# A change to a kernel

A Trainium2 kernel in Tile for eight cores. Each change is traced through the code before it is run; then its result is given, and at the end why.

## The inputs

From the reference program:

~~~python
kernel_name = 'mk_vit_tower_d1_tok_img768_r4_4aaa94'
~~~

The reference program's inputs, by name, type and shape, before any split over the cores:

~~~text
x: bfloat16 [64, 3, 224, 224]
L0_tok_W: bfloat16 [768, 192]
L0_tok_b: bfloat16 [192]
L0_tok_pos_table: bfloat16 [197, 192]
L0_tok_class_token: bfloat16 [1, 1, 192]
L0_attn_qkv_w: bfloat16 [576, 192]
L0_attn_qkv_b: bfloat16 [576]
L0_attn_proj_w: bfloat16 [192, 192]
L0_attn_proj_b: bfloat16 [192]
L0_ffn_w_router: bfloat16 [8, 192]
L0_ffn_expert_bias: bfloat16 [8]
L0_ffn_Wg: bfloat16 [8, 384, 192]
L0_ffn_Wu: bfloat16 [8, 384, 192]
L0_ffn_Wd: bfloat16 [8, 192, 384]
L0_ffn_sg: bfloat16 [384, 192]
L0_ffn_su: bfloat16 [384, 192]
L0_ffn_sd: bfloat16 [192, 384]
~~~

## The kernel

This version passes the check below.

~~~python
import concourse.bass as bass
import concourse.tile as tile
from concourse import mybir
from concourse.masks import make_identity
from concourse.kernels.custom_comms.mesh import tile_mesh_allgather_device
BF = mybir.dt.bfloat16
FH = mybir.dt.float16
F32 = mybir.dt.float32
I32 = mybir.dt.int32
ACTF = mybir.ActivationFunctionType
OP = mybir.AluOpType
AX = mybir.AxisListType
NB = 8
NP = 4
T = 128
S0 = 70
N = 198
NT = 197
N2 = 2 * N
D = 192
NH = 12
NE = 8
F = 384
THR = 4.52e-5
GROUPS = [[0,1],[2],[3]]
LAG = 1
FILL = 0
ENGS = {mybir.EngineType.PE, mybir.EngineType.Activation}
U32 = mybir.dt.uint32
def input_shard_spec():
    return {"x": (("core_a", "core_b", "hbm"), None, None, None)}
def kernel(tc, ins, outs):
    nc = tc.nc
    out = outs[0]
    cols = [0.0]
    def mm(o, lhsT, rhs, start, stop):
        cols[0] += lhsT.shape[0] / 128 * o.free_size()
        nc.tensor.matmul(o, lhsT, rhs, start=start, stop=stop)
    def tr(o, i, idn):
        cols[0] += i.shape[0] / 128 * idn.shape[-1]
        nc.tensor.transpose(o, i, idn)
    x = ins["x"]
    W = ins["L0_tok_W"]
    qkv_w = ins["L0_attn_qkv_w"]
    qkv_b = ins["L0_attn_qkv_b"]
    proj_w = ins["L0_attn_proj_w"]
    proj_b = ins["L0_attn_proj_b"]
    with (
        tc.tile_pool(name="const", bufs=1) as cp,
        tc.tile_pool(name="big", bufs=1) as big,
        tc.tile_pool(name="work", bufs=2) as wk,
        tc.tile_pool(name="work3", bufs=3) as wk3,
        tc.tile_pool(name="work4", bufs=5) as wk4,
        tc.tile_pool(name="dram", bufs=1, space=bass.MemoryType.DRAM) as dp,
        tc.tile_pool(name="pw", bufs=7, space=bass.MemoryType.PSUM) as pw,
        tc.tile_pool(name="po", bufs=1, space=bass.MemoryType.PSUM) as po,
    ):
        dwt = cp.tile([128, 512], BF, name="dwt")
        nc.vector.memset(dwt[:], 0.0)
        wemb = cp.tile([112, 16, D], BF, name="wemb")
        xts = []
        for p in range(NP):
            xt = big.tile([112, 32 + 3136], BF, name="xt", tag=f"xt{p % 2}")
            nc.vector.memset(xt[:, 0:16], 0.0)
            nc.vector.memset(xt[:, 16 + 3136 :], 0.0)
            xts.append(xt)
        def load_x(p, eng):
            for s in range(2):
                for c in range(3):
                    q0 = 64 * s + 16 * c
                    eng.dma_start(
                        xts[p][q0 : q0 + 16, 16 : 16 + 3136].rearrange("p (h w) -> p h w", w=224),
                        x[2 * p + s, c].rearrange("(h p) w -> p h w", p=16),
                    )
        for s in range(2):
            nc.scalar.dma_start(
                wemb[64 * s : 64 * s + 48, :, :],
                W.rearrange("(p w) d -> p w d", w=16),
            )
        load_x(0, nc.sync)
        pos = cp.tile([T, 2, D], BF, name="pos")
        bb = cp.tile([T, 2, D], BF, name="bb")
        nc.vector.memset(pos[:, 1, :], 0.0)
        wq = cp.tile([96, 6, D], BF, name="wq")
        nc.gpsimd.dma_start(wq[:], qkv_w.rearrange("(a p) c -> p a c", p=96))
        for t in range(2):
            nr = T - t
            nc.scalar.dma_start(pos[0:nr, t, :], ins["L0_tok_pos_table"][S0 * t : S0 * t + nr, :])
            nc.scalar.dma_start(bb[:, t, :], ins["L0_tok_b"][:].partition_broadcast(T))
        nc.scalar.dma_start(bb[0:1, 0, :], ins["L0_tok_class_token"][0])
        wqk0 = cp.tile([128, 768], BF, name="wqk0")
        wqk1 = cp.tile([128, 768], BF, name="wqk1")
        wv0 = cp.tile([128, D], BF, name="wv0")
        wv1 = cp.tile([128, D], BF, name="wv1")
        wp0 = cp.tile([128, D], BF, name="wp0")
        wp1 = cp.tile([128, D], BF, name="wp1")
        wr0 = cp.tile([128, NE], BF, name="wr0")
        wr1 = cp.tile([128, NE], BF, name="wr1")
        for z in (wqk0, wqk1):
            nc.vector.memset(z[:], 0.0)
        for z in (wv1, wp1, wr1):
            nc.vector.memset(z[0:64, :], 0.0)
        for qk in range(2):
            nc.scalar.dma_start(
                wqk1[0:1, qk * 384 : (qk + 1) * 384].rearrange("o (h e) -> o h e", e=32)[:, :, 0:16],
                qkv_b[qk * D : (qk + 1) * D].rearrange("(o h d) -> o h d", o=1, d=16),
            )
        nc.scalar.dma_start(wv1[0:1, :], qkv_b[2 * D : 3 * D].rearrange("(o d) -> o d", o=1))
        load_x(1, nc.sync)
        wp = cp.tile([96, 2, D], BF, name="wp")
        nc.gpsimd.dma_start(wp[:], proj_w.rearrange("(a p) c -> p a c", p=96))
        nc.gpsimd.dma_start(wp1[0:1, :], proj_b[:].rearrange("(o d) -> o d", o=1))
        wr = cp.tile([NE, D], BF, name="wr")
        nc.gpsimd.dma_start(wr[:], ins["L0_ffn_w_router"][:, :])
        ebias = cp.tile([T, NE], BF, name="ebias")
        nc.gpsimd.dma_start(ebias[:], ins["L0_ffn_expert_bias"][:].partition_broadcast(T))
        ident = cp.tile([128, 128], FH, name="ident")
        make_identity(nc, ident[:])
        identb = cp.tile([128, 128], BF, name="identb")
        make_identity(nc, identb[:])
        posb = cp.tile([T, 2, D], F32, name="posb")
        nc.vector.tensor_tensor(posb[:], pos[:], bb[:], OP.add)
        def w_transpose(ap, d0, d1, pad):
            k = ap.shape[0]
            ps = pw.tile([128, 2, 512], BF, name="ptr", tag="pw")
            tr(ps[:, 0, 0:k], ap[:, 0:128], identb[0:k, 0:k])
            tr(ps[64:128, 1, 0:k], ap[:, 128:192], identb[0:k, 0:k])
            s0, s1 = ps[:, 0, 0:k], ps[64:128, 1, 0:k]
            if pad:
                d0 = d0.rearrange("p (h e) -> p h e", e=32)[:, :, 0:16]
                d1 = d1.rearrange("p (h e) -> p h e", e=32)[:, :, 0:16]
                s0 = s0.rearrange("p (h d) -> p h d", d=16)
                s1 = s1.rearrange("p (h d) -> p h d", d=16)
            nc.scalar.copy(d0, s0)
            nc.vector.tensor_copy(d1, s1)
        for a in range(4):
            w_transpose(wq[:, a, :], wqk0[:, 192 * a : 192 * a + 192], wqk1[64:128, 192 * a : 192 * a + 192], True)
        for a in range(2):
            w_transpose(wq[:, 4 + a, :], wv0[:, 96 * a : 96 * a + 96], wv1[64:128, 96 * a : 96 * a + 96], False)
        kick = pw.tile([T, 512], F32, name="kick", tag="pw")
        for i in range(10):
            mm(kick[:], dwt[:, 0:128], dwt[:], start=True, stop=True)
        kout = cp.tile([1, 2], F32, name="kout")
        nc.vector.tensor_copy(kout[:], kick[0:1, 0:2])
        def late_weights():
            for a in range(2):
                w_transpose(wp[:, a, :], wp0[:, 96 * a : 96 * a + 96], wp1[64:128, 96 * a : 96 * a + 96], False)
            w_transpose(wr[:], wr0[:, :], wr1[64:128, :], False)
            yield
        wgT = big.tile([128, NE + 1, 2, F], BF, name="wgT")
        wuT = big.tile([128, NE + 1, 2, F], BF, name="wuT")
        wdT = big.tile([128, NE + 1, 3, D], BF, name="wdT")
        for e in [NE] + list(range(NE)):
            if e == 0:
                load_x(2, nc.sync)
            if e == 6:
                load_x(3, nc.sync)
            g_src = ins["L0_ffn_Wg"][e] if e < NE else ins["L0_ffn_sg"]
            u_src = ins["L0_ffn_Wu"][e] if e < NE else ins["L0_ffn_su"]
            d_src = ins["L0_ffn_Wd"][e] if e < NE else ins["L0_ffn_sd"]
            for c, lo in ((0, 0), (1, 64)):
                nc.sync.dma_start_transpose(wgT[:, e, c, :], g_src[:, lo : lo + 128])
                nc.sync.dma_start_transpose(wuT[:, e, c, :], u_src[:, lo : lo + 128])
            nc.sync.dma_start_transpose(wdT[:, e, :, :], d_src[:, :])
        h = big.tile([T, 2 * NB, D], F32, name="h")
        vaug = big.tile([T, NB, 2, NH, 17], FH, name="vaug")
        nc.vector.memset(vaug[:], 1.0)
        dup = 2 * T - N
        vmask = cp.tile([T, 2], F32, name="vmask")
        nc.gpsimd.memset(vmask[:], 1.0)
        nc.gpsimd.affine_select(
            out=vmask[:, 1:2], in_=vmask[:, 1:2], compare_op=OP.is_ge, fill=0.0,
            base=-dup, pattern=[[0, 1]], channel_multiplier=1,
        )
        nc.gpsimd.affine_select(
            out=vmask[:, 1:2], in_=vmask[:, 1:2], compare_op=OP.not_equal, fill=0.0,
            base=-(T - 1), pattern=[[0, 1]], channel_multiplier=1,
        )
        for b in range(NB):
            nc.gpsimd.tensor_scalar(vaug[:, b, 1, :, 16], vaug[:, b, 1, :, 16], vmask[:, 1:2], None, OP.mult)
        aug = []
        for i in range(5):
            a = big.tile([128, N2 if i == 0 else N], FH, name=f"aug{i}")
            nc.gpsimd.memset(a[0:64, :], 0.0)
            nc.gpsimd.memset(a[0:1, :], 1.0)
            aug.append(a)
        spads = []
        for i in range(2):
            a = big.tile([T, 2, NH, 32], FH, name=f"spad{i}")
            nc.gpsimd.memset(a[:], 0.0)
            spads.append(a)
        kmul = cp.tile([128, 1], F32, name="kmul")
        kadd = cp.tile([128, 1], F32, name="kadd")
        nc.gpsimd.memset(kmul[:], 1.0)
        nc.gpsimd.memset(kadd[:], 0.0)
        for j in range(4):
            for z, fv in ((kmul, 0.0), (kadd, 1.0)):
                nc.gpsimd.affine_select(
                    out=z[:], in_=z[:], compare_op=OP.not_equal, fill=fv,
                    base=-16 - 32 * j, pattern=[[0, 1]], channel_multiplier=1,
                )
        mhalf = cp.tile([T, 4], F32, name="mhalf")
        nc.gpsimd.memset(mhalf[:], -0.5)
        tri = cp.tile([T, T], BF, name="tri")
        nc.gpsimd.memset(tri[:], 1.0)
        nc.gpsimd.affine_select(
            out=tri[:], in_=tri[:], compare_op=OP.is_ge, fill=0.0,
            base=-1, pattern=[[1, T]], channel_multiplier=-1,
        )
        ones = cp.tile([T, T], BF, name="ones")
        nc.gpsimd.memset(ones[:], 1.0)
        iota = cp.tile([T, T], BF, name="iota")
        nc.gpsimd.iota(iota[:], [[1, T]], base=0, channel_multiplier=0, allow_small_or_imprecise_dtypes=True)
        rev = cp.tile([T, NE], F32, name="rev")
        nc.gpsimd.iota(rev[:], [[-1, NE]], base=NE, channel_multiplier=0, allow_small_or_imprecise_dtypes=True)
        GR = []
        G_OF = {}
        for gi, pairs in enumerate(GROUPS):
            nt = 4 * len(pairs)
            nblk = (2 * NT * 2 * len(pairs) + NE * (T - 1)) // T
            g = dict(pairs=pairs, nt=nt, nblk=nblk)
            g["oh"] = big.tile([T, nt, 2, NE], F32, name=f"oh{gi}")
            g["msk"] = big.tile([T, nt + 1, NE], BF, name=f"msk{gi}")
            nc.gpsimd.memset(g["msk"][:, nt, :], 0.0)
            g["w"] = big.tile([T, nt, 2], F32, name=f"wt{gi}")
            val = big.tile([T, nt, 2], F32, name=f"val{gi}")
            nc.gpsimd.iota(val[:, :, 0], [[0, nt]], base=0, channel_multiplier=1, allow_small_or_imprecise_dtypes=True)
            nc.gpsimd.iota(val[:, :, 1], [[1, nt]], base=0, channel_multiplier=0, allow_small_or_imprecise_dtypes=True)
            nc.gpsimd.tensor_tensor(
                val[:].rearrange("p (s t) k -> p s t k", t=2), val[:].rearrange("p (s t) k -> p s t k", t=2),
                vmask[:].unsqueeze(1).unsqueeze(3).to_broadcast([T, nt // 2, 2, 2]), OP.mult,
            )
            g["val"] = val
            g["xd"] = dp.tile([nt * T, D], FH, name=f"xd{gi}")
            g["ys"] = dp.tile([nblk * T, D], BF, name=f"ys{gi}")
            GR.append(g)
            for i, p in enumerate(pairs):
                G_OF[p] = (g, 4 * i)
        xg1s = []
        for i in range(3):
            a = big.tile([128, 2 * T], FH, name=f"xg1_{i}")
            nc.gpsimd.memset(a[0:64, :], 0.0)
            xg1s.append(a)
        def rsqrt(dst, src, n):
            xm = wk3.tile([T, n], F32, name="xm", tag="xm")
            tmp = wk3.tile([T, n], F32, name="tmp", tag="tmp")
            nc.vector.tensor_scalar(xm[:], src, 1e-24, None, OP.max)
            nc.vector.tensor_scalar(
                tmp[:].bitcast(I32), xm[:].bitcast(I32), 1, None, OP.logical_shift_right
            )
            nc.vector.tensor_scalar(
                dst.bitcast(I32), tmp[:].bitcast(I32), -1.0, float(0x5F3759DF), OP.mult, OP.add
            )
            for _ in range(2):
                nc.vector.tensor_tensor(tmp[:], dst, dst, OP.mult)
                nc.vector.scalar_tensor_tensor(tmp[:], tmp[:], -0.5, xm[:], OP.mult, OP.mult)
                nc.vector.scalar_tensor_tensor(dst, tmp[:], 1.5, dst, OP.add, OP.mult)
        def ln_stats(b):
            st = wk3.tile([T, 2, 6], F32, name="st", tag="st")
            mv = wk3.tile([T, 2, 2], F32, name="mv", tag="mv")
            for t in range(2):
                nc.vector.bn_stats(st[:, t, :], h[:, 2 * b + t, :])
                nc.vector.bn_aggr(mv[:, t, :], st[:, t, :])
            rs = wk3.tile([T, 2], F32, name="rs", tag="rs")
            nc.gpsimd.tensor_scalar(rs[:], mv[:, :, 1], 1e-5, None, OP.add)
            nc.gpsimd.tensor_tensor(rs[:], rs[:], mhalf[:, 0:2], OP.pow)
            return b, mv, rs
        def ln_apply(args, dst):
            b, mv, rs = args
            nb = wk3.tile([T, 2], F32, name="nb", tag="nb")
            nc.vector.scalar_tensor_tensor(nb[:], mv[:, :, 0], -1.0, rs[:], OP.mult, OP.mult)
            for t in range(2):
                nc.scalar.activation(
                    dst[:, t, :], h[:, 2 * b + t, :], ACTF.Identity, scale=rs[:, t : t + 1], bias=nb[:, t : t + 1]
                )
        def transpose_pair(srcs, dst0, dst1):
            ps = pw.tile([128, 2, 2, 256], FH, name="ptr", tag="pw")
            for s in range(2):
                for t in range(2):
                    o = S0 * t
                    tr(ps[:, 0, s, o : o + T], srcs[s][:, t, 0:128], ident[0:T, 0:T])
                    tr(ps[64:128, 1, s, o : o + T], srcs[s][:, t, 128:192], ident[0:T, 0:T])
            nc.vector.tensor_copy(dst0[:].rearrange("p (s n) -> p s n", s=2), ps[:, 0, :, 0:N])
            nc.scalar.copy(dst1[64:128, :].rearrange("p (s n) -> p s n", s=2), ps[64:128, 1, :, 0:N])
        def transpose_img(src, dst0, dst1):
            ps = pw.tile([128, 2, 256], FH, name="ptr", tag="pw")
            for t in range(2):
                o = S0 * t
                tr(ps[:, 0, o : o + T], src[:, t, 0:128], ident[0:T, 0:T])
                tr(ps[64:128, 1, o : o + T], src[:, t, 128:192], ident[0:T, 0:T])
            nc.vector.tensor_copy(dst0, ps[:, 0, 0:N])
            nc.scalar.copy(dst1, ps[64:128, 1, 0:N])
        def tok_mm(ps_ap, l0, l1, o, r0, r1):
            mm(ps_ap, l0[:, o : o + T], r0, start=True, stop=False)
            mm(ps_ap, l1[:, o : o + T], r1, start=False, stop=True)
        def attn_out(o_ps, dst):
            rl = wk3.tile([T, 2, NH], F32, name="rl", tag="rl")
            nc.vector.reciprocal(rl[:], o_ps[:, :, :, 16])
            nc.vector.tensor_tensor(
                dst[:].rearrange("p t (h d) -> p t h d", d=16), o_ps[:, :, :, 0:16],
                rl[:].unsqueeze(3).to_broadcast([T, 2, NH, 16]), OP.mult,
            )
        def av(o_ps, E, u, b):
            for hh in range(2):
                hd = 2 * u + hh
                for i in range(2):
                    for t in range(2):
                        c = t * N + S0 * i
                        mm(
                            o_ps[:, i, hd, :], E[:, hh, c : c + T], vaug[:, b, t, hd, :],
                            start=(t == 0), stop=(t == 1),
                        )
        PS = [dict() for _ in range(NP)]
        x2T = {}
        def pre(p):
            xt = xts[p]
            st = PS[p]
            pse = [pw.tile([T, 2, 256], F32, name="pemb", tag="pw") for _ in range(2)]
            for t in range(2):
                for w in range(16):
                    for s in range(2):
                        st_ = S0 * 16 * t + w
                        mm(
                            pse[s][:, t, 0:D],
                            xt[64 * s : 64 * s + 48, st_ : st_ + (T - 1) * 16 + 1 : 16],
                            wemb[64 * s : 64 * s + 48, w, :],
                            start=(w == 0), stop=(w == 15),
                        )
                    if w == 7:
                        yield
                if t == 0:
                    yield
            lns = []
            for s in range(2):
                b = 2 * p + s
                nc.vector.tensor_tensor(h[:, 2 * b : 2 * b + 2, :], pse[s][:, :, 0:D], posb[:], OP.add)
                lns.append(ln_stats(b))
            yield
            yield
            xn = []
            for s in range(2):
                xb = wk.tile([T, 2, D], FH, name="xb", tag=f"xb{s}")
                ln_apply(lns[s], xb)
                xn.append(xb)
            yield
            yield
            hT0 = wk.tile([128, N2], FH, name="hT0", tag="hT0")
            hT1 = aug[0]
            transpose_pair(xn, hT0, hT1)
            yield
            qk = wk.tile([128, 6, N2], FH, name="qk", tag="qk")
            st["qk"] = qk
            for m in (0, 3, 1, 4, 2, 5):
                ps = pw.tile([128, 512], F32, name="pqk", tag="pw")
                mm(ps[:, 0:N2], wqk0[:, 128 * m : 128 * m + 128], hT0[:], start=True, stop=False)
                mm(ps[:, 0:N2], wqk1[:, 128 * m : 128 * m + 128], hT1[:], start=False, stop=True)
                nc.scalar.copy(qk[:, m, :], ps[:, 0:N2])
                if m >= 3:
                    yield
            for s in range(2):
                b = 2 * p + s
                ps = pw.tile([T, 2, 256], F32, name="pv", tag="pw")
                for t in range(2):
                    tok_mm(ps[:, t, 0:D], hT0, hT1, s * N + S0 * t, wv0[:], wv1[:])
                for t in range(2):
                    nc.scalar.activation(
                        vaug[:, b, t, :, 0:16], ps[:, t, 0:D].rearrange("p (h d) -> p h d", d=16),
                        ACTF.Identity, scale=vmask[:, t : t + 1],
                    )
            yield
        class Unit:
            def __init__(self, kind, p, s, u):
                self.kind, self.p, self.s, self.u = kind, p, s, u
            def scores(self):
                p, s, u = self.p, self.s, self.u
                st = PS[p]
                sss = []
                E = wk4.tile([T, 2, N2], BF, name="E", tag="E")
                for hh in range(2):
                    ss = pw.tile([T, 512], F32, name="ss", tag="pw")
                    hd = 2 * u + hh
                    g, j = hd // 4, hd % 4
                    r = slice(32 * j, 32 * j + 32)
                    for t in range(2):
                        if self.kind == 1:
                            qk = st["qk"]
                            c = s * N + S0 * t
                            lhs, rhs = qk[r, 3 + g, c : c + T], qk[r, g, s * N : (s + 1) * N]
                        else:
                            sT, sK = st["sT", s]
                            lhs, rhs = sK[r, g, S0 * t : S0 * t + T], sT[r, g, :]
                        mm(ss[:, t * N : (t + 1) * N], lhs, rhs, start=True, stop=True)
                    sss.append(ss)
                for hh in range(2):
                    nc.scalar.activation(E[:, hh, :], sss[hh][:, 0:N2], ACTF.Exp, scale=0.25 if self.kind == 1 else 10.0)
                self.E = E
            def mask(self):
                if self.kind == 2:
                    M = wk.tile([T, 2, N2], BF, name="M", tag="M")
                    nc.vector.tensor_scalar(M[:], self.E[:], THR, None, OP.is_ge)
                    Em = wk3.tile([T, 2, N2], BF, name="Em", tag="Em")
                    nc.vector.tensor_tensor(Em[:], M[:], self.E[:], OP.mult)
                    self.E = Em
            def av(self):
                p, s, u = self.p, self.s, self.u
                st = PS[p]
                if u == 0:
                    st["po"] = po.tile([T, 2, NH, 17], F32, name="po", tag="po")
                av(st["po"], self.E, u, 2 * p + s)
                if u == 5:
                    o = wk.tile([T, 2, D], FH, name="o", tag=f"o{self.kind}_{s}")
                    attn_out(st["po"], o)
                    st[("o", self.kind, s)] = o
        def mid(p, s):
            st = PS[p]
            yield
            yield
            yield
            oT0 = wk.tile([128, N], FH, name="oT0", tag="oT0")
            a = aug[1 + s]
            transpose_img(st["o", 1, s], oT0[:], a[64:128, :])
            yield
            ps = pw.tile([T, 2, 256], F32, name="pproj", tag="pw")
            for t in range(2):
                tok_mm(ps[:, t, 0:D], oT0, a, S0 * t, wp0[:], wp1[:])
            pj = wk.tile([T, 2, D], F32, name="pj", tag="pj")
            nc.scalar.copy(pj[:], ps[:, :, 0:D])
            sq = wk.tile([T, 2, D], F32, name="sq", tag="sq")
            nc.scalar.activation(sq[:], ps[:, :, 0:D], ACTF.Square)
            yield
            ssum = wk.tile([T, 2 * NH], F32, name="ssum", tag="ssum")
            nc.vector.tensor_reduce(ssum[:], sq[:].rearrange("p t (h d) -> p (t h) d", d=16), AX.X, OP.add)
            ri = wk.tile([T, 2 * NH], F32, name="ri", tag="ri")
            rsqrt(ri[:], ssum[:], 2 * NH)
            r2 = wk.tile([T, 2 * NH], F32, name="r2", tag="r2")
            nc.vector.tensor_tensor(r2[:], ri[:], ri[:], OP.mult)
            spad = spads[s]
            nc.vector.tensor_tensor(
                spad[:, :, :, 0:16], pj[:].rearrange("p t (h d) -> p t h d", d=16),
                ri[:].rearrange("p (t h) -> p t h", t=2).unsqueeze(3).to_broadcast([T, 2, NH, 16]), OP.mult,
            )
            nc.vector.scalar_tensor_tensor(
                spad[:].rearrange("p t h e -> p (t h) e")[:, :, 16], ssum[:], -1.0, r2[:], OP.mult, OP.mult
            )
            yield
            yield
            yield
            sps = pw.tile([128, 3, 256], FH, name="sps", tag="pw")
            for g in range(3):
                for t in range(2):
                    tr(
                        sps[:, g, S0 * t : S0 * t + T],
                        spad[:, t, 4 * g : 4 * g + 4, :].rearrange("p a e -> p (a e)"), ident[0:T, 0:T],
                    )
            sT = wk.tile([128, 3, N], FH, name="sT", tag=f"sT{s}")
            nc.vector.tensor_copy(sT[:], sps[:, :, 0:N])
            sK = wk.tile([128, 3, N], FH, name="sK", tag=f"sK{s}")
            nc.scalar.activation(sK[:], sps[:, :, 0:N], ACTF.Identity, scale=kmul[:, 0:1], bias=kadd[:, 0:1])
            st["sT", s] = (sT, sK)
            yield
        def post(p, s):
            st = PS[p]
            b = 2 * p + s
            g, t0 = G_OF[p]
            if p not in x2T:
                xT0 = big.tile([128, N2], FH, name=f"xT0_{p}")
                xT1 = big.tile([128, N2], FH, name=f"xT1_{p}")
                nc.gpsimd.memset(xT1[0:64, :], 0.0)
                x2T[p] = (xT0, xT1)
            xT0, xT1 = x2T[p]
            yield
            yield
            yield
            oT0 = wk.tile([128, N], FH, name="oT0", tag="oT0b")
            a = aug[3 + s]
            transpose_img(st["o", 2, s], oT0[:], a[64:128, :])
            yield
            ps = pw.tile([T, 2, 256], F32, name="pproj", tag="pw")
            for t in range(2):
                tok_mm(ps[:, t, 0:D], oT0, a, S0 * t, wp0[:], wp1[:])
            nc.vector.tensor_tensor(h[:, 2 * b : 2 * b + 2, :], h[:, 2 * b : 2 * b + 2, :], ps[:, :, 0:D], OP.add)
            ln = ln_stats(b)
            yield
            yield
            xb = wk.tile([T, 2, D], FH, name="xb", tag=f"xb{s}")
            ln_apply(ln, xb)
            yield
            yield
            transpose_img(xb, xT0[:, s * N : (s + 1) * N], xT1[64:128, s * N : (s + 1) * N])
            r0 = (t0 + 2 * s) * T
            nc.sync.dma_start(g["xd"][r0 : r0 + 2 * T, :].rearrange("(t p) d -> p t d", p=T), xb[:])
            yield
        def router(p):
            g, t0 = G_OF[p]
            xT0, xT1 = x2T[p]
            lg = pw.tile([T, 4, NE], F32, name="lg", tag="pw")
            for s in range(2):
                for t in range(2):
                    tok_mm(lg[:, 2 * s + t, :], xT0, xT1, s * N + S0 * t, wr0[:], wr1[:])
            sh = [T, 4, NE]
            def small(nm):
                return wk.tile([T, 4], F32, name=nm, tag=nm)
            def bc(a):
                return a[:].unsqueeze(2).to_broadcast(sh)
            mx = small("mx")
            nc.vector.tensor_reduce(mx[:], lg[:], AX.X, OP.max)
            ex = wk.tile(sh, F32, name="ex", tag="ex")
            nc.vector.tensor_tensor(ex[:], lg[:], bc(mx), OP.subtract)
            nc.scalar.activation(ex[:], ex[:], ACTF.Exp)
            yield
            sm = small("sm")
            nc.vector.tensor_reduce(sm[:], ex[:], AX.X, OP.add)
            rsm = small("rsm")
            nc.vector.reciprocal(rsm[:], sm[:])
            sc = wk.tile(sh, F32, name="sc", tag="sc")
            nc.vector.tensor_tensor(sc[:], ex[:], bc(rsm), OP.mult)
            sel = wk.tile(sh, F32, name="sel", tag="sel")
            nc.vector.tensor_tensor(sel[:], sc[:], ebias[:].unsqueeze(1).to_broadcast(sh), OP.add)
            oh = g["oh"][:, t0 : t0 + 4, :, :]
            mk = wk.tile(sh, F32, name="mk", tag="mk")
            m1 = small("m1")
            ts = wk.tile([T, 4, 2], F32, name="ts", tag="ts")
            for k in range(2):
                nc.vector.tensor_reduce(m1[:], sel[:], AX.X, OP.max)
                nc.vector.tensor_tensor(mk[:], sel[:], bc(m1), OP.is_equal)
                nc.vector.tensor_tensor(mk[:], mk[:], rev[:].unsqueeze(1).to_broadcast(sh), OP.mult)
                nc.vector.tensor_reduce(m1[:], mk[:], AX.X, OP.max)
                nc.vector.tensor_tensor(oh[:, :, k, :], mk[:], bc(m1), OP.is_equal)
                nc.vector.tensor_tensor(mk[:], oh[:, :, k, :], sc[:], OP.mult)
                nc.vector.tensor_reduce(ts[:, :, k], mk[:], AX.X, OP.add)
                if k == 0:
                    nc.vector.scalar_tensor_tensor(sel[:], oh[:, :, 0, :], -1e30, sel[:], OP.mult, OP.add)
            nc.vector.tensor_tensor(sm[:], ts[:, :, 0], ts[:, :, 1], OP.add)
            rs2 = small("rs2")
            nc.vector.tensor_scalar(sm[:], sm[:], 1e-9, 2.0, OP.add, OP.mult)
            nc.vector.reciprocal(rs2[:], sm[:])
            nc.vector.tensor_tensor(g["w"][:, t0 : t0 + 4, :], ts[:], rs2[:].unsqueeze(2).to_broadcast([T, 4, 2]), OP.mult)
            nc.vector.tensor_tensor(
                oh.rearrange("p (s t) k e -> p s t (k e)", t=2), oh.rearrange("p (s t) k e -> p s t (k e)", t=2),
                vmask[:].unsqueeze(1).unsqueeze(3).to_broadcast([T, 2, 2, 2 * NE]), OP.mult,
            )
            nc.vector.tensor_tensor(g["msk"][:, t0 : t0 + 4, :], oh[:, :, 0, :], oh[:, :, 1, :], OP.add)
            yield
        def dispatch(g):
            nt, nblk = g["nt"], g["nblk"]
            msk, oh = g["msk"], g["oh"]
            for _ in range(4):
                yield
            rk = pw.tile([T, 512], F32, name="rk", tag="pw")
            mm(rk[:, 0 : (nt + 1) * NE], tri[:], msk[:].rearrange("p t e -> p (t e)"), start=True, stop=False)
            for t in range(nt):
                mm(
                    rk[:, (t + 1) * NE : (nt + 1) * NE].rearrange("p (t e) -> p t e", e=NE), ones[:],
                    msk[:, t, :].unsqueeze(1).to_broadcast([T, nt - t, NE]), start=False, stop=(t == nt - 1),
                )
            ti = wk.tile([T, NE], I32, name="ti", tag="ti")
            nc.vector.tensor_scalar(ti[:], rk[:, nt * NE : (nt + 1) * NE], float(T - 1), None, OP.add)
            nc.vector.tensor_scalar(ti[:], ti[:], 7, None, OP.logical_shift_right)
            cs = wk.tile([T, 4, 16], F32, name="cs", tag="cs")
            nc.vector.memset(cs[:], 0.0)
            nc.vector.tensor_copy(cs[:, 0, 8:16], ti[:])
            for i in range(3):
                d = 1 << i
                nc.vector.tensor_tensor(cs[:, i + 1, 8:16], cs[:, i, 8:16], cs[:, i, 8 - d : 16 - d], OP.add)
            be = wk.tile([1, nblk, NE], F32, name="be", tag="be")
            nc.vector.tensor_tensor(
                be[:], cs[0:1, 3, 8:16].unsqueeze(1).to_broadcast([1, nblk, NE]),
                iota[0:1, 0:nblk].unsqueeze(2).to_broadcast([1, nblk, NE]), OP.is_le,
            )
            bf_ = wk.tile([1, nblk], F32, name="bf_", tag="bf_")
            nc.vector.tensor_reduce(bf_[:], be[:], AX.X, OP.add)
            bi = wk.tile([1, nblk], I32, name="bi", tag="bi")
            nc.vector.tensor_scalar(bi[:], bf_[:], float(NE - 1), None, OP.min)
            g["bi"] = bi
            yield
            ex = wk.tile([T, NE], F32, name="exc", tag="exc")
            nc.vector.tensor_tensor(ex[:], cs[:, 3, 8:16], cs[:, 0, 8:16], OP.subtract)
            sl = wk.tile([T, nt, NE], F32, name="sl", tag="sl")
            nc.vector.scalar_tensor_tensor(
                sl[:], ex[:].unsqueeze(1).to_broadcast([T, nt, NE]), float(T),
                rk[:, 0 : nt * NE].rearrange("p (t e) -> p t e", e=NE), OP.mult, OP.add,
            )
            so = wk.tile([T, nt, 2, NE], F32, name="so", tag="so")
            nc.vector.tensor_tensor(so[:], oh[:], sl[:].unsqueeze(2).to_broadcast([T, nt, 2, NE]), OP.mult)
            sf = wk.tile([T, nt * 2], F32, name="sf", tag="sf")
            nc.vector.tensor_reduce(sf[:], so[:].rearrange("p t k e -> p (t k) e"), AX.X, OP.add)
            si = big.tile([T, nt * 2], U32, name="si", tag=f"si{nt}_{g['pairs'][0]}")
            nc.vector.tensor_copy(si[:], sf[:])
            g["si"] = si
            li = wk.tile([T, 2, nt * 2], U32, name="li", tag="li")
            nc.vector.tensor_scalar(li[:, 0, :], si[:], 7, None, OP.logical_shift_right)
            nc.vector.tensor_scalar(li[:, 1, :], si[:], 127, None, OP.bitwise_and)
            lf = wk.tile([T, 2, nt * 2], F32, name="lf", tag="lf")
            nc.vector.tensor_copy(lf[:], li[:])
            yield
            eq = big.tile([T, nt * 2, nblk], F32, name="eq", tag="eq_1")
            nc.vector.tensor_tensor(
                eq[:], lf[:, 0, :].unsqueeze(2).to_broadcast([T, nt * 2, nblk]),
                iota[:, 0:nblk].unsqueeze(1).to_broadcast([T, nt * 2, nblk]), OP.is_equal,
            )
            B = big.tile([T, nt, 2, 2, nblk], BF, name="B", tag="B_1")
            for q in range(2):
                for k in range(2):
                    nc.vector.tensor_tensor(
                        B[:, :, k, q, :], eq[:].rearrange("p (t k) n -> p t k n", k=2)[:, :, k, :],
                        g["val"][:, :, q : q + 1].to_broadcast([T, nt, nblk]), OP.mult,
                    )
            yield
            for _ in range(2):
                yield
            ivp = pw.tile([T, 512], F32, name="ivp", tag="pw")
            for i in range(nt * 2):
                A_ = wk3.tile([T, T], BF, name="A_", tag="A_")
                nc.vector.tensor_scalar(A_[:], iota[:], lf[:, 1, i : i + 1], None, OP.is_equal)
                mm(
                    ivp[:, 0 : 2 * nblk], A_[:], B[:, i // 2, i % 2, :, :].rearrange("p q n -> p (q n)"),
                    start=(i == 0), stop=(i == nt * 2 - 1),
                )
                if i % 8 == 7:
                    yield
            iv0 = wk.tile([T, nblk], F32, name="iv0", tag="iv0")
            nc.vector.tensor_copy(iv0[:], ivp[:, 0:nblk])
            iv = wk.tile([T, nblk], U32, name="iv", tag="iv")
            nc.vector.scalar_tensor_tensor(iv[:], ivp[:, nblk : 2 * nblk], float(T), iv0[:], OP.mult, OP.add)
            g["xg"] = []
            for j in range(nblk):
                xg = big.tile([T, D], FH, name="xg", tag=f"xg{j % 10}")
                nc.gpsimd.indirect_dma_start(
                    xg[:], None, g["xd"][:, :], bass.IndirectOffsetOnAxis(ap=iv[:, j : j + 1], axis=0)
                )
                g["xg"].append(xg)
            yield
        def ffn_core(e, xs, act, n):
            gp = pw.tile([128, 512], F32, name="gp", tag="pw")
            up = pw.tile([128, 512], F32, name="up", tag="pw")
            for ps, w in ((gp, wgT), (up, wuT)):
                for f in range(3):
                    for c in range(2):
                        wsl = w[:, e, c, 128 * f : 128 * f + 128] if isinstance(e, int) else w[:, bass.ds(e, 1), c, 128 * f : 128 * f + 128]
                        mm(ps[:, n * f : n * f + n], wsl, xs[c], start=(c == 0), stop=(c == 1))
            sg = wk3.tile([128, 3 * n], BF, name="sg", tag="sg")
            nc.scalar.activation(sg[:], gp[:, 0 : 3 * n], ACTF.Tanh, scale=0.5)
            gs = wk3.tile([128, 3 * n], BF, name="gs", tag="gs")
            nc.vector.scalar_tensor_tensor(gs[:], sg[:], 1.0, gp[:, 0 : 3 * n], OP.add, OP.mult)
            nc.vector.tensor_tensor(act[:].rearrange("p f n -> p (f n)"), gs[:], up[:, 0 : 3 * n], OP.mult)
        def routed(g):
            nblk = g["nblk"]
            xcur = {}
            acts = {}
            es = {}
            def s1(j):
                if j % 2 == 0:
                    k = min(2, nblk - j)
                    ps = pw.tile([128, 2, 2, T], FH, name="xps", tag="pw")
                    for i in range(k):
                        tr(ps[:, 0, i, :], g["xg"][j + i][:, 0:128], ident[:])
                        tr(ps[64:128, 1, i, :], g["xg"][j + i][:, 128:192], ident[:])
                    x0 = wk3.tile([128, 2 * T], FH, name="xg0", tag="xg0")
                    x1 = xg1s[(j // 2) % 3]
                    nc.scalar.copy(x0[:, 0 : k * T], ps[:, 0, 0:k, :].rearrange("p i n -> p (i n)"))
                    nc.scalar.copy(x1[64:128, 0 : k * T], ps[64:128, 1, 0:k, :].rearrange("p i n -> p (i n)"))
                    for i in range(k):
                        xcur[j + i] = (x0[:, i * T : (i + 1) * T], x1[:, i * T : (i + 1) * T])
            def s2(j):
                _, v = nc.values_load_multi_w_load_instructions(
                    g["bi"][0:1, j : j + 1], engines=[mybir.EngineType.PE], min_val=0, max_val=NE - 1,
                    skip_runtime_bounds_check_because="clamped to NE - 1 when computed",
                )
                es[j] = v[0]
                acts[j] = wk4.tile([128, 3, T], BF, name="actb", tag="actb")
                ffn_core(es[j], xcur[j], acts[j], T)
            def s3(j):
                yps = pw.tile([T, 512], F32, name="yps", tag="pw")
                for f in range(3):
                    mm(yps[:, 0:D], acts[j][:, f, :], wdT[:, bass.ds(es[j], 1), f, :], start=(f == 0), stop=(f == 2))
                yb = wk3.tile([T, D], BF, name="yb", tag="yb")
                nc.scalar.copy(yb[:], yps[:, 0:D])
                nc.sync.dma_start(g["ys"][j * T : (j + 1) * T, :], yb[:])
            for i in range(nblk + 3):
                if i < nblk:
                    s1(i)
                if 0 <= i - 1 < nblk:
                    s2(i - 1)
                if 0 <= i - 3 < nblk:
                    s3(i - 3)
                yield
        def shared(p):
            xT0, xT1 = x2T[p]
            def down(q, act):
                yps = pw.tile([T, 512], F32, name="yps", tag="pw")
                for f in range(3):
                    mm(yps[:, 0:D], act[:, f, :], wdT[:, NE, f, :], start=(f == 0), stop=(f == 2))
                hq = h[:, 4 * p + q, :]
                nc.vector.scalar_tensor_tensor(hq, yps[:, 0:D], 0.5, hq, OP.mult, OP.add)
            acts = []
            for q in range(5):
                if q < 4:
                    o = (q // 2) * N + S0 * (q % 2)
                    act = wk4.tile([128, 3, T], BF, name="actb", tag="actb")
                    ffn_core(NE, (xT0[:, o : o + T], xT1[:, o : o + T]), act, T)
                    acts.append(act)
                if q > 0:
                    down(q - 1, acts[q - 1])
                yield
        def combine(g):
            nq = 4 * len(g["pairs"])
            yks = {}
            def gather(i):
                for k in range(2):
                    yg = wk.tile([T, D], BF, name="yg", tag=f"yg{i % 2}_{k}")
                    nc.gpsimd.indirect_dma_start(
                        yg[:], None, g["ys"][:, :],
                        bass.IndirectOffsetOnAxis(ap=g["si"][:, 2 * i + k : 2 * i + k + 1], axis=0),
                    )
                    yks[i, k] = yg
            for i in range(min(3, nq)):
                gather(i)
            yield
            yield
            yield
            for pi, p in enumerate(g["pairs"]):
                for q in range(4):
                    i = 4 * pi + q
                    if i + 3 < nq:
                        gather(i + 3)
                    if q % 2 == 0:
                        ob = wk.tile([T, 2, D], BF, name="ob", tag="ob")
                    hq = h[:, 4 * p + q, :]
                    nc.vector.scalar_tensor_tensor(hq, yks[i, 0][:], g["w"][:, i, 0:1], hq, OP.mult, OP.add)
                    nc.vector.scalar_tensor_tensor(ob[:, q % 2, :], yks[i, 1][:], g["w"][:, i, 1:2], hq, OP.mult, OP.add)
                    if q % 2 == 1:
                        send(2 * p + q // 2, ob)
                    yield
        def send(b, ob):
            allp = wk.tile([T, 8, 2 * D], BF, name="allp", tag="allp")
            tile_mesh_allgather_device(
                tc, allp[:], ob[:].rearrange("p a d -> p (a d)"), "R P F -> S P R F", replica_groups=[list(range(8))]
            )
            v = allp[:].rearrange("p r (t d) -> p r t d", t=2)
            ov = out[:, :, :].rearrange("(r b) n d -> n r b d", r=8)
            nc.sync.dma_start(ov[0:T, :, b, :], v[:, :, 0, :])
            nc.sync.dma_start(ov[T:NT, :, b, :], v[2 * T - N : T - 1, :, 1, :])
        done = set()
        started = set()
        active = []
        images = []
        for i in range(2 * NP + LAG):
            if i < 2 * NP:
                images.append((1, i // 2, i % 2))
            if i >= LAG:
                images.append((2, (i - LAG) // 2, (i - LAG) % 2))
        names = {}
        def task(name, gen, needs):
            names[name] = (gen, needs)
        for p in range(NP):
            task(f"pre{p}", lambda p=p: pre(p), ([f"pre{p - 1}"] if p else []) + ([f"a1{p - 2}{s}" for s in range(2)] if p > 1 else []))
            if p == 0:
                task("late", late_weights, ["pre0"])
        for p in range(NP):
            for s in range(2):
                task(f"mid{p}{s}", lambda p=p, s=s: mid(p, s), [f"a1{p}{s}", "late"])
                task(f"post{p}{s}", lambda p=p, s=s: post(p, s), [f"a2{p}{s}"])
            task(f"router{p}", lambda p=p: router(p), [f"post{p}0", f"post{p}1"])
        for gi, g in enumerate(GR):
            prev = [f"routed{gi - 1}"] if gi else []
            task(f"disp{gi}", lambda g=g: dispatch(g), [f"router{p}" for p in g["pairs"]])
            for p in g["pairs"]:
                task(f"shared{p}", lambda p=p: shared(p), [f"router{p}"] + ([f"shared{p - 1}"] if p else []))
            task(f"routed{gi}", lambda g=g: routed(g), [f"disp{gi}"] + prev)
            task(f"comb{gi}", lambda g=g: combine(g), [f"routed{gi}"] + [f"shared{p}" for p in g["pairs"]] + ([f"comb{gi - 1}"] if gi else []))
        def sides(new=True):
            if new:
                for nm, (gen, needs) in names.items():
                    if nm not in started and all(d in done for d in needs):
                        started.add(nm)
                        active.append([nm, gen(), None])
            for item in list(active):
                nm, it, last = item
                if last is None and not new:
                    continue
                try:
                    item[2] = next(it)
                except StopIteration:
                    active.remove(item)
                    done.add(nm)
        pipe = [None] * 3
        units = []
        n_done = len(names) + 4 * NP
        with tc.manual_schedule(engines=ENGS):
            while len(done) < n_done:
                cur = None
                if not units:
                    for im in images:
                        if (f"pre{im[1]}" if im[0] == 1 else f"mid{im[1]}{im[2]}") in done:
                            units = [Unit(*im, u) for u in range(6)]
                            images.remove(im)
                            break
                if units:
                    cur = units.pop(0)
                    cur.scores()
                sides()
                if pipe[0]:
                    pipe[0].mask()
                sides(False)
                if pipe[-1]:
                    c = pipe[-1]
                    c.av()
                    if c.u == 5:
                        done.add(f"a{c.kind}{c.p}{c.s}")
                sides(False)
                pipe = [cur] + pipe[:-1]
~~~

## The check

Each version is built for the chip and then run in the instruction-level simulator with its race detector on. The run must end, and the outputs must be finite and agree with the reference within bounds. A version can fail by a data race, a semaphore race, a deadlock, NaN or inf, wrong values, a read of memory that it has not written, or a refusal by the build. The simulator fills memory that was never written with NaN and refuses most reads of bytes that still belong to an earlier tile. Tile gives a tile its slot at its first write; tiles of one tag take their slots in the order in which the code first writes them, while other ready work may be reordered; a deadlock over slots is found when the kernel is built. The race detector takes semaphore waits and drains, with what follows from them, as order. Queue order serves between TensorE's matmuls and transposes, except in the row-tile case below; on another engine it does not order a compute instruction's write after an earlier compute instruction's read, whatever the distance. It also counts as data races, when nothing orders them, two engines on one PSUM bank and 32-partition quadrant, reads included; two matmuls from different row tiles of one tiling mode into one bank and quadrant; and two Pool instructions in which different Q7 cores both read or both write the same 16 partitions, the cores being counted from each operand's start partition. A wait on an engine's compute instruction covers its earlier compute instructions. Most reads of SBUF or PSUM bytes last written under another tensor's name are refused, padding included.

## Change 1, to the kernel above

~~~diff
--- before.py
+++ after.py
@@ -23,7 +23,9 @@
 F = 384
 THR = 4.52e-5
 GROUPS = [[0,1],[2],[3]]
-LAG = 1
+LAG = 2
+BIG = 1e30
+HOPS = 2
 FILL = 0
 ENGS = {mybir.EngineType.PE, mybir.EngineType.Activation}
 U32 = mybir.dt.uint32
@@ -199,6 +201,15 @@
                     out=z[:], in_=z[:], compare_op=OP.not_equal, fill=fv,
                     base=-16 - 32 * j, pattern=[[0, 1]], channel_multiplier=1,
                 )
+        k256 = cp.tile([128, 1], F32, name="k256")
+        nc.gpsimd.tensor_scalar(k256[:], kadd[:], 256.0, None, OP.mult)
+        mpad = cp.tile([T, 2, NH, 32], FH, name="mpad")
+        smx = cp.tile([T, 2], F32, name="smx")
+        qs = cp.tile([128, 3, N], FH, name="qs")
+        ks = cp.tile([128, 3, N], FH, name="ks")
+        Ex = cp.tile([T, 2, N2], BF, name="Ex")
+        onef = cp.tile([T, 1], F32, name="onef")
+        nc.gpsimd.memset(onef[:], 1.0)
         mhalf = cp.tile([T, 4], F32, name="mhalf")
         nc.gpsimd.memset(mhalf[:], -0.5)
         tri = cp.tile([T, T], BF, name="tri")
@@ -300,6 +311,7 @@
                 dst[:].rearrange("p t (h d) -> p t h d", d=16), o_ps[:, :, :, 0:16],
                 rl[:].unsqueeze(3).to_broadcast([T, 2, NH, 16]), OP.mult,
             )
+            return rl
         def av(o_ps, E, u, b):
             for hh in range(2):
                 hd = 2 * u + hh
@@ -409,8 +421,75 @@
                 av(st["po"], self.E, u, 2 * p + s)
                 if u == 5:
                     o = wk.tile([T, 2, D], FH, name="o", tag=f"o{self.kind}_{s}")
-                    attn_out(st["po"], o)
+                    rl = attn_out(st["po"], o)
+                    if self.kind == 1:
+                        if s == 0:
+                            st["ok"] = wk.tile([T, 4, 2 * NH], F32, name="okt", tag="okt")
+                        ok = st["ok"]
+                        lsum = st["po"][:, :, :, 16]
+                        nc.vector.tensor_scalar(
+                            ok[:, 2 * s, :].rearrange("p (t h) -> p t h", t=2), lsum, BIG, None, OP.is_le
+                        )
+                        nc.vector.tensor_scalar(
+                            ok[:, 2 * s + 1, :].rearrange("p (t h) -> p t h", t=2), rl[:], BIG, None, OP.is_le
+                        )
                     st[("o", self.kind, s)] = o
+        def check(p):
+            st = PS[p]
+            ok1 = wk.tile([T, 1], F32, name="ok1", tag="ok1")
+            nc.vector.tensor_reduce(ok1[:], st["ok"][:].rearrange("p a b -> p (a b)"), AX.X, OP.min)
+            for _ in range(HOPS):
+                yield
+            cnt = pw.tile([T, 512], F32, name="cnt", tag="pw")
+            mm(cnt[0:1, 0:1], ok1[:], onef[:], start=True, stop=True)
+            bad = wk.tile([1, 1], I32, name="bad", tag="bad")
+            nc.vector.tensor_scalar(bad[:], cnt[0:1, 0:1], float(T) - 0.5, None, OP.is_le)
+            yield
+            yield
+            rv = nc.values_load(
+                bad[0:1, 0:1], engines=ENGS | {mybir.EngineType.DVE}, min_val=0, max_val=1,
+                skip_runtime_bounds_check_because="a comparison gives 0 or 1",
+            )
+            with tc.If(rv > 0):
+                for s in range(2):
+                    safe_attn1(p, s)
+            yield
+        def safe_attn1(p, s):
+            st = PS[p]
+            qk = st["qk"]
+            sl = slice(s * N, (s + 1) * N)
+            bank = pw.tile([T, 512], F32, name="bank", tag="pw")
+            o_ps = pw.tile([T, 2, NH, 17], F32, name="obank", tag="pw")
+            ps = bank[:].rearrange("p (t n) -> p t n", t=2)
+            nc.vector.memset(mpad[:], 0.0)
+            for hd in range(NH):
+                g, j = hd // 4, hd % 4
+                r = slice(32 * j, 32 * j + 32)
+                for t in range(2):
+                    c = s * N + S0 * t
+                    nc.tensor.matmul(ps[:, t, 0:NT], qk[r, g, c : c + T], qk[r, 3 + g, s * N : s * N + NT], start=True, stop=True)
+                nc.vector.tensor_reduce(smx[:], ps[:, :, 0:NT], AX.X, OP.max)
+                nc.vector.tensor_scalar(mpad[:, :, hd, 16], smx[:], -1.0 / 256, None, OP.mult)
+            sps = bank[:].bitcast(FH)[:, 0:768].rearrange("p (g n) -> p g n", g=3)
+            for g in range(3):
+                for t in range(2):
+                    nc.tensor.transpose(
+                        sps[:, g, S0 * t : S0 * t + T],
+                        mpad[:, t, 4 * g : 4 * g + 4, :].rearrange("p a e -> p (a e)"), ident[0:T, 0:T],
+                    )
+            nc.vector.tensor_tensor(qs[:], qk[:, 0:3, sl], sps[:, :, 0:N], OP.add)
+            nc.vector.tensor_scalar(ks[:], qk[:, 3:6, sl], k256[:, 0:1], None, OP.add)
+            nc.vector.memset(ks[:, :, NT:N], 0.0)
+            for u in range(6):
+                for hh in range(2):
+                    hd = 2 * u + hh
+                    g, j = hd // 4, hd % 4
+                    r = slice(32 * j, 32 * j + 32)
+                    for t in range(2):
+                        nc.tensor.matmul(bank[:, t * N : (t + 1) * N], ks[r, g, S0 * t : S0 * t + T], qs[r, g, :], start=True, stop=True)
+                    nc.scalar.activation(Ex[:, hh, :], bank[:, 0:N2], ACTF.Exp, scale=0.25)
+                av(o_ps, Ex, u, 2 * p + s)
+            attn_out(o_ps, st["o", 1, s])
         def mid(p, s):
             st = PS[p]
             yield
@@ -753,12 +832,14 @@
         def task(name, gen, needs):
             names[name] = (gen, needs)
         for p in range(NP):
-            task(f"pre{p}", lambda p=p: pre(p), ([f"pre{p - 1}"] if p else []) + ([f"a1{p - 2}{s}" for s in range(2)] if p > 1 else []))
+            task(f"pre{p}", lambda p=p: pre(p), ([f"pre{p - 1}"] if p else []) + ([f"chk{p - 2}"] if p > 1 else []))
             if p == 0:
                 task("late", late_weights, ["pre0"])
         for p in range(NP):
             for s in range(2):
-                task(f"mid{p}{s}", lambda p=p, s=s: mid(p, s), [f"a1{p}{s}", "late"])
+                if s == 0:
+                    task(f"chk{p}", lambda p=p: check(p), [f"a1{p}0", f"a1{p}1"])
+                task(f"mid{p}{s}", lambda p=p, s=s: mid(p, s), [f"chk{p}", "late"])
                 task(f"post{p}{s}", lambda p=p, s=s: post(p, s), [f"a2{p}{s}"])
             task(f"router{p}", lambda p=p: router(p), [f"post{p}0", f"post{p}1"])
         for gi, g in enumerate(GR):
~~~

### Trace

1. Hunks in order.
 - Constants: `LAG` goes from 1 to 2; `BIG` and `HOPS` are new.
 - Const pool: `k256`, `mpad`, `smx`, `qs`, `ks`, `Ex` and `onef` are new.
 - `attn_out` returns `rl`.
 - `Unit.av`, kind 1: two DVE comparisons write tile `okt` from `po` column 16 and from `rl`.
 - `check`: DVE min, fp32 matmul into `cnt` (tag `pw`), comparison into `bad`, register load, `tc.If`.
 - `safe_attn1`: `bank` and `obank` (tag `pw`), inside the If only.
 - Tasks: `chk{p}` is new. `pre{p}` needs `chk{p-2}`, and `mid{p}{s}` needs `chk{p}`.

2. Does the Python loop still end? `names` gains four tasks and `n_done = len(names) + 4 * NP` follows. The 16 extra entries are the `a1` and `a2` marks. `chk0` needs `a100` and `a101`, which need only `pre0`. `pre2` needs `chk0`, and `mid00` needs `chk0` and `late`. No cycle appears.

3. Image order with `LAG = 2`: (1,0,0), (1,0,1), (1,1,0), (2,0,0), (1,1,1), (2,0,1), (1,2,0) and so on, ending (2,3,0), (2,3,1). The list has 16 images, and the picker takes the first ready one. After (1,0,1), `chk0` has five yields and `mid00` nine, at up to three advances per trip, so (2,0,0) may be unready after (1,1,0). Then (1,1,1) goes first, which is harmless.

4. Can a tag be written a third time before its first tile's last use is coded?
 - `qk`, two slots: `pre2` writes slot 0 again. The last use of p=0 is in the `chk0` body, and `pre2` waits for `chk0`.
 - `o1_0`: p=2 writes it only after all of `pre2`, with more than ten yields. `mid00` starts after the same `chk0` and reads it on its fourth step.
 - `sT0`: `mid20` needs `a121`. The (2,0,0) image stands earlier in the list and is ready long before, so its scores are coded first.
 - `okt`: p=2 reuses p=0's slot, whose only reader, `ok1`, is coded at the start of `chk0`.

5. Is all of `okt` written before the reduction? For s=0 the rows are 0 and 1; for s=1 they are 2 and 3. Each row has 24 values viewed as `(t h)` = 2 × 12, matching `po[:, :, :, 16]` and `rl`. `chk` needs both images. (1,p,0) precedes (1,p,1) in the list under the same readiness test, so `st["ok"]` exists at s=1. Covered.

6. `po` has one slot. The new DVE read of `lsum` follows the reciprocal on the same tile and delays its release by one instruction. The next image's `av` at u=0 is coded later.

7. The count matmul: `ok1` [128,1] fp32 stationary, `onef` [128,1] fp32 moving, output [1,1] with `start=True`. `onef` is set by a Pool memset. Is threshold 127.5 met? With ordinary row sums, each at most 1e30 with a reciprocal at most 1e30, all 128 rows give 1.0. The sum is exactly 128, `128 <= 127.5` is false and `bad` is 0. `cnt` has one PSUM reader, and only its written element is read.

8. The branch: the register is loaded on PE, Activation and DVE. The body uses `nc.tensor`, `nc.vector` and `nc.scalar` (`attn_out` is all DVE), with no Pool or DMA. The engine set matches the body. How the builder balances waits around an untaken If lies in lines not printed.

9. PSUM slots at the If: the body needs two of seven. Tiles that can be open across yields are two `pemb` tiles plus one of `rk` or `ivp`; `ss`, `gp`, `up`, `yps`, `lg` and `pproj` are read in the step that writes them. That is about five, so the If can get its slots from releases coded earlier.

10. Would the body's matmuls from different row tiles meet in one bank? Head `hd` writes `bank` from rows 32j for both t, one row tile. Then `tensor_reduce` reads both halves, and head `hd+1` overwrites the same columns and must wait for that read. In the second loop the `Exp` read of `bank[:, 0:N2]` separates heads in the same way. The Trainium skill's PSUM page lists a collision between different row tiles in one bank and quadrant; the intervening DVE or ACT read keeps them apart in time.

11. Shapes in the body:
 - `bank` is 2048 B. The fp16 view takes 768 of 1024 elements as 3 × 256, transposes reach 70 + 128 = 198, and N is read.
 - `obank` is 2·12·17·4 = 1632 B, one bank.
 - `qs` adds one SBUF and one PSUM operand, within the one-PSUM-input rule for VectorE.
 - `mpad` is memset whole; `smx`, `qs`, `ks` and `Ex` are written before use.
 - `k256` comes from `kadd`, written just above it.

12. SBUF, bytes per partition, padded to 32.
 - Old const: 19872.
 - Big: `xt` 12672, expert weights 38016, `h` 12288, `vaug` 6528, `aug` 2464, `spad` 3072, group tiles 1632, `xg1` 1536, `si` 128, `eq` and `B` 2560, `xg` 3840, `xT` 6400; together 91136.
 - `work`: about 32416 × 2 = 64832. `work3`: 4736 × 3 = 14208. `work4`: 2368 × 5 = 11840.
 - Old total: 201888.
 - New: `mpad` 1536, `qs` 1216, `ks` 1216, `Ex` 1600, three small tiles 96, and two slots each of `okt` 384, `ok1` 32 and `bad` 32, giving 896; together 6560.
 - New total: 208448. The skill's SBUF page gives about 208 KiB usable, so about 4,400 B remain. Anything the collective helper allocates is not printed, which leaves a small doubt.

13. Values: with the branch untaken, `o` is what `attn_out` wrote, and reordering the images changes no arithmetic. `spads[s]` and `aug[1 + s]` are rewritten by the next pair's `mid`, coded after the earlier one's reads. `vaug` is per image and stays for kind 2. The Pool mask on `vaug` is unchanged.

14. Weighing: no certain fault was met. The riskiest new access is `mid`'s read of `st["o", 1, s]` after a conditional rewrite; the need `[f"chk{p}", "late"]` puts it after the If in code, and Tile tracks the same tile. Remaining doubts are the roughly 4 KiB of spare SBUF and the builder's handling of an If under the manual schedule. The forecast is a pass.

Verdict before the run: it passes the check (chance of passing: 75 in 100).

### Result

The version passed the check.

## Why change 1 passed

A near version deadlocked:

~~~text
concourse.bass_interp.DeadlockException: Deadlock detected!
Tile cs_7215 (needed by I-7216, InstMemset from kernel.py::639) is waiting for a slot of tag 'cs' (without tag= or offset=, a tile's tag is its name) of pool 'work' (bufs=2); all of that tag's slots are held by cs_4845, cs_6282.
Tile E_1116 (needed by I-1028, BassTileConditionalBlock from kernel.py::448) is waiting for a slot of tag 'E' (without tag= or offset=, a tile's tag is its name) of pool 'work4' (bufs=5); only 4 of that tag's slots are held (by E_1014, E_958, E_976, E_997), but this control-flow block can't start until as many are free as its body uses.
[cut]
~~~

From that version to this one:

~~~diff
--- before.py
+++ after.py
@@ -204,4 +204,9 @@
         k256 = cp.tile([128, 1], F32, name="k256")
         nc.gpsimd.tensor_scalar(k256[:], kadd[:], 256.0, None, OP.mult)
+        mpad = cp.tile([T, 2, NH, 32], FH, name="mpad")
+        smx = cp.tile([T, 2], F32, name="smx")
+        qs = cp.tile([128, 3, N], FH, name="qs")
+        ks = cp.tile([128, 3, N], FH, name="ks")
+        Ex = cp.tile([T, 2, N2], BF, name="Ex")
         onef = cp.tile([T, 1], F32, name="onef")
         nc.gpsimd.memset(onef[:], 1.0)
@@ -454,17 +459,17 @@
             qk = st["qk"]
             sl = slice(s * N, (s + 1) * N)
-            mpad = wk.tile([T, 2, NH, 32], FH, name="mpad", tag="mpad")
+            bank = pw.tile([T, 512], F32, name="bank", tag="pw")
+            o_ps = pw.tile([T, 2, NH, 17], F32, name="obank", tag="pw")
+            ps = bank[:].rearrange("p (t n) -> p t n", t=2)
             nc.vector.memset(mpad[:], 0.0)
             for hd in range(NH):
                 g, j = hd // 4, hd % 4
                 r = slice(32 * j, 32 * j + 32)
-                ps = pw.tile([T, 2, 256], F32, name="srow", tag="pw")
                 for t in range(2):
                     c = s * N + S0 * t
                     nc.tensor.matmul(ps[:, t, 0:NT], qk[r, g, c : c + T], qk[r, 3 + g, s * N : s * N + NT], start=True, stop=True)
-                mx = wk.tile([T, 2], F32, name="smx", tag="smx")
-                nc.vector.tensor_reduce(mx[:], ps[:, :, 0:NT], AX.X, OP.max)
-                nc.vector.tensor_scalar(mpad[:, :, hd, 16], mx[:], -1.0 / 256, None, OP.mult)
-            sps = pw.tile([128, 3, 256], FH, name="smT", tag="pw")
+                nc.vector.tensor_reduce(smx[:], ps[:, :, 0:NT], AX.X, OP.max)
+                nc.vector.tensor_scalar(mpad[:, :, hd, 16], smx[:], -1.0 / 256, None, OP.mult)
+            sps = bank[:].bitcast(FH)[:, 0:768].rearrange("p (g n) -> p g n", g=3)
             for g in range(3):
                 for t in range(2):
@@ -473,21 +478,16 @@
                         mpad[:, t, 4 * g : 4 * g + 4, :].rearrange("p a e -> p (a e)"), ident[0:T, 0:T],
                     )
-            qs = wk.tile([128, 3, N], FH, name="qs", tag="qs")
             nc.vector.tensor_tensor(qs[:], qk[:, 0:3, sl], sps[:, :, 0:N], OP.add)
-            ks = wk.tile([128, 3, N], FH, name="ks", tag="ks")
             nc.vector.tensor_scalar(ks[:], qk[:, 3:6, sl], k256[:, 0:1], None, OP.add)
             nc.vector.memset(ks[:, :, NT:N], 0.0)
-            o_ps = po.tile([T, 2, NH, 17], F32, name="po", tag="po")
             for u in range(6):
-                E = wk4.tile([T, 2, N2], BF, name="E", tag="E")
                 for hh in range(2):
                     hd = 2 * u + hh
                     g, j = hd // 4, hd % 4
                     r = slice(32 * j, 32 * j + 32)
-                    ss = pw.tile([T, 512], F32, name="ss", tag="pw")
                     for t in range(2):
-                        nc.tensor.matmul(ss[:, t * N : (t + 1) * N], ks[r, g, S0 * t : S0 * t + T], qs[r, g, :], start=True, stop=True)
-                    nc.scalar.activation(E[:, hh, :], ss[:, 0:N2], ACTF.Exp, scale=0.25)
-                av(o_ps, E, u, 2 * p + s)
+                        nc.tensor.matmul(bank[:, t * N : (t + 1) * N], ks[r, g, S0 * t : S0 * t + T], qs[r, g, :], start=True, stop=True)
+                    nc.scalar.activation(Ex[:, hh, :], bank[:, 0:N2], ACTF.Exp, scale=0.25)
+                av(o_ps, Ex, u, 2 * p + s)
             attn_out(o_ps, st["o", 1, s])
         def mid(p, s):
~~~

The easiest place to break is the conditional block in `check`. It is emitted by `sides()` while attention units are still open. Right after `cur.scores()`, with the pipe full of kind 1 units, four `E` tiles are live: the current unit's and the three in `pipe`. Their last readers, `c.av()`, are coded after the block on PE, whose order the manual schedule fixes.

The near version allocated `E` inside the block, from the same five-slot tag. Its message states the rule: the block "can't start until as many are free as its body uses". It shows four slots held, by E_1014, E_958, E_976 and E_997. One was free, too few for that body, and the holders likely wait behind the block. The stuck `cs_7215` is likely a consequence further on.

Here the block takes no `E` slot: `Ex = cp.tile([T, 2, N2], BF, name="Ex")` has a tag of its own, as do `mpad`, `smx`, `qs` and `ks`. The output no longer needs the single `po` slot, which the next image may hold. From shared tags the body takes `bank` and `obank`, of the seven-slot tag `pw`, and, through `attn_out`, `rl`, of a three-slot tag whose other tiles are last read in the step that writes them. The tiles of `pw` left open across yields are few: two `pemb`, and `rk` or `ivp`. Score banks `ss` are read by the `Exp` in the same `scores()` call. The passing build confirms that the block finds its slots.

On a chip. No chip run of this version is shown, and a pass in the simulator leaves that open.

The trace in hindsight. The forecast was right. Step 9 decided it: it asked whether the block can get its slots from releases coded earlier, and its answer for `pw` held. It did not count the four open `E` tiles, the pressure that stopped the near version, nor say that the body avoids `E` and `po`. Step 14 named another access as the riskiest. Step 3 holds one false statement: it gives a task up to three advances per trip. Every `yield` is bare, so `item[2]` stays `None` and `sides(False)` skips every task; a task advances once per trip. The step's conclusion, that (1,1,1) may go first without harm, stands.

Step 9's two counts one `safe_attn1` call; the block makes two calls, so four `pw` tiles are written in it, besides two `rl` tiles that the step leaves out. Whether the builder asks for two or four is not printed. The byte sums of step 12 recount to 208448, and the pass settles its doubt about space. It also settles step 8's doubt about the If at build time. Whether any simulated run took the branch is not shown.

To carry over. To carry over, per tag: when a conditional block is put into a software pipeline under a manual schedule, count for each tag its body uses the tiles still open at that point that the body does not use itself and whose last reader is coded after the block on an engine whose order the schedule fixes, or waits for work so coded; where there are any, the remaining slots must cover the tiles that the body first writes, or its scratch can take tags of its own.
